# A change to a kernel

A Trainium2 kernel in raw Bass. Each change is traced through the code before it is run; then its result is given, and at the end why.

## The inputs

From the reference program:

~~~python
kernel_name = 'mk_decoder_preln_d1_seqx_r4_fae1e5'
~~~

The reference program's inputs, by name, type and shape:

~~~text
x: float32 [2, 1024, 256]
ctx_768: float32 [2, 154, 192]
L0_attn_Wq: float32 [256, 256]
L0_attn_bq: float32 [256]
L0_attn_Wk: float32 [256, 256]
L0_attn_bk: float32 [256]
L0_attn_Wv: float32 [256, 256]
L0_attn_bv: float32 [256]
L0_attn_Wo: float32 [256, 256]
L0_attn_bo: float32 [256]
L0_xattn_w_q: float32 [256, 1024]
L0_xattn_w_k: float32 [192, 1024]
L0_xattn_w_v: float32 [192, 1024]
L0_xattn_w_o: float32 [1024, 256]
L0_xattn_b_o: float32 [256]
L0_ffn_w_router: float32 [16, 256]
L0_ffn_gate_up_proj: float32 [16, 256, 1024]
L0_ffn_down_proj: float32 [16, 512, 256]
L0_ffn_w_gate: float32 [512, 256]
L0_ffn_w_up: float32 [512, 256]
L0_ffn_w_down: float32 [256, 512]
~~~

## The kernel

This version passes the check below. Parts that the changes do not touch are left out, as marked.

~~~python
from contextlib import ExitStack
import numpy as np
import concourse.bass as bass
from concourse import mybir
F32 = mybir.dt.float32
BF16 = mybir.dt.bfloat16
U32 = mybir.dt.uint32
I32 = mybir.dt.int32
ALU = mybir.AluOpType
ACT = mybir.ActivationFunctionType
AX = mybir.AxisListType
P = 128
B, S, C = 2, 1024, 256
CB = 4
CT = CB * P
NCH = B * S // CT
FC = C // P
NBLK = B * S // P
EPS = 1e-5
NEG = -1.0e30
H, HD = 16, 16
GH = 4
NG = B * H // GH
VW = 32
SELF_SCALE = HD ** -0.5
Q_PART = (0, 0, 0, 1, 1, 2)
K_PART = (0, 1, 2, 0, 1, 0)
NPROD = len(Q_PART)
RUNS = ((0, 3), (3, 2), (5, 1))
KROWS = NPROD * HD
KROWS_M = KROWS + 3
QB = S // P
STEPS = [(qc, kb) for qc in range(S // CT) for kb in [*range(qc * CB, (qc + 1) * CB), *range(qc * CB)]]
NST = len(STEPS)
UNITS = [(h, qb) for h in range(GH) for qb in (0,1,2,3,4,5,6,7)]
NU = len(UNITS)
UNITS_AT = {2: 4, 3: 4, 4: 4, 5: 4, 6: 4, 7: 4, 8: 4, 9: 4}
UNIT_STEPS = list(UNITS_AT)
assert sum(UNITS_AT.values()) == NU
SPLIT_STEP = UNIT_STEPS[-1] + 1
TURN_STEP = (CB + 1, 1)
TURNS = NU + 3
P_SLOTS, S_SLOTS = 8, 3
XH, XD = 16, 64
SK, CD = 154, 192
CK = CD // 2
PAIRS = XH // 2
PK = 2 * SK
KC = 103
NKC = 3
XI = XH * XD
XSCALE = XD ** -0.5
XU = PAIRS * CB
T_LAG, PV_LAG = 3, 5
E, F = 16, 512
FF = F // P
WS = 4
NT = 32
def bcast_rows(v):
    return v.rearrange("(o n) -> o n", o=1).to_broadcast((P, v.shape[0]))
def build(nc, x, ctxT, wq, bq, wk, bk, wv, bv, wo, bo, wqx, wkx, wvx, wox, box, wr, wgu, wdn, wsg, wsu, wsd, out):
    parts_d = nc.dram_tensor("qk_parts", (3, 2, B, C, S), BF16, kind="Internal").ap()
    vx_d = nc.dram_tensor("cross_values", (B, SK, XI), F32, kind="Internal").ap()
    xg_d = nc.dram_tensor("expert_rows_in", (NT * P, C), F32, kind="Internal").ap()
    yg_d = nc.dram_tensor("expert_rows_out", (NT * P, C), F32, kind="Internal").ap()
    with ExitStack() as ctx:
        def sb(name, shape, dt=F32, where=ctx):
            return where.enter_context(nc.sbuf_tensor(name, shape, dt))
        def sem(name):
            return ctx.enter_context(nc.semaphore(name))
        x_all = sb("x_all", [P, NBLK, C])
        ident = sb("ident", [P, P])
        identb = sb("identb", [P, P], BF16)
        maskq = sb("maskq", [P, P], BF16)
        maskk = sb("maskk", [P, P], BF16)
        before = sb("before", [P, P], BF16)
        onesb = sb("onesb", [P, P], BF16)
        xn_all = sb("xn_all", [P, NBLK, C])
        stats = sb("stats", [P, CB, 6])
        mv = sb("mv", [P, CB, 2])
# ... lines 81 to 87 left out
        wr_s = sb("wr_s", [P, FC, E])
        zeros = sb("zeros", [P, C])
        with ExitStack() as attn:
            y_tok = sb("y_tok", [P, NG // 2, QB, 2 * GH * HD], F32, attn)
# ... lines 92 to 128 left out
                xnT_all = sb("xnT_all", [P, FC, B * S], F32, late)
                wsg_s = sb("wsg_s", [P, FC, F], F32, late)
                wsu_s = sb("wsu_s", [P, FC, F], F32, late)
                wsd_s = sb("wsd_s", [P, FF, C], F32, late)
        with ExitStack() as moe:
            sgl = sb("sgl", [P, CT], F32, moe)
            shT = sb("shT", [P, FF, CT], F32, moe)
            lg_all = sb("lg_all", [P, NBLK, E], F32, moe)
            mx = sb("mx", [P, NBLK], F32, moe)
            emx = sb("emx", [P, NBLK], F32, moe)
            score = sb("score", [P, NBLK], F32, moe)
            em99 = sb("em99", [P, E], F32, moe)
            cand = sb("cand", [P, NBLK, E], F32, moe)
            pick = sb("pick", [P, NBLK], F32, moe)
            onehot = sb("onehot", [P, NBLK, E], F32, moe)
            onehotb = sb("onehotb", [P, NBLK, E], BF16, moe)
            steps128 = sb("steps128", [P, NBLK], F32, moe)
            over = sb("over", [P, E, NBLK], F32, moe)
            tiles = sb("tiles", [P, E], F32, moe)
            ones_e = sb("ones_e", [P, E], F32, moe)
            ends = sb("ends", [P, E], F32, moe)
            base_t = sb("base", [P, E], F32, moe)
            posf = sb("posf", [P, NBLK], F32, moe)
            pos = sb("pos", [P, NBLK], U32, moe)
            tno = sb("tno", [1, NT], F32, moe)
            passed = sb("passed", [1, NT, E], F32, moe)
            eotf = sb("eotf", [1, NT], F32, moe)
            eot = sb("eot", [1, NT], I32, moe)
            act_s = [sb(f"act{s}", [P, FF, P], F32, moe) for s in range(2)]
            hT = [sb(f"hT{s}", [P, FF, P], F32, moe) for s in range(2)]
            yo = [sb(f"yo{s}", [P, C], F32, moe) for s in range(2)]
            xgT = [sb(f"xgT{s}", [P, FC, P], F32, moe) for s in range(2)]
            xg = [sb(f"xg{s}", [P, C], F32, moe) for s in range(WS)]
            wgu_s = [sb(f"wgu{s}", [P, FC, 2 * F], F32, moe) for s in range(WS)]
            wdn_s = [sb(f"wdn{s}", [P, FF, C], F32, moe) for s in range(WS)]
        ps = ctx.enter_context(nc.psum_tensor("ps", [P, 8, 512], F32))
        passed_wait = {e: sem(f"passed_{e}") for e in ("dve", "pool", "pe")}
        def wait_apart(eng, name, which, value):
            eng.wait_ge(which, value)
            eng.sem_inc(passed_wait[name], 1)
        class Use:
            def __init__(self, n, slot):
                self.n, self.slot = n, slot
        def use_before(j):
            return Use(j, j % 2)
        def units_of(k):
            first = sum(n for kk, n in UNITS_AT.items() if kk < k)
            return range(first, first + UNITS_AT[k])
        def use_of(g, s, what, u=0, last=False):
            before_out = units_of(TURN_STEP[0])[-1] + 1
            j = {"unit": u + (u >= before_out), "out0": before_out, "max": NU + 1, "out1": NU + 2}[what]
            if last:
                j = {"out0": 0, "out1": 1}[what]
            return Use(g * TURNS + (NU + 1 + j), (NU + 1 + s * TURNS + j) % 2)
        MT_ALL = NU + 1 + (NG - 1) * TURNS + 2 + 2
        class Chain:
            def __init__(self, eng, name):
                self.eng, self.sem, self.base, self.n = eng, sem(name), 0, 0
            def add(self, ins):
                ins.then_inc(self.sem, 1)
                self.n += 1
            def wait(self):
                self.eng.wait_ge(self.sem, self.base + self.n)
            def wait_apart(self, name):
                wait_apart(self.eng, name, self.sem, self.base + self.n)
            def turn(self, i, per):
                self.start, self.per = self.base + self.n, per
                self.base, self.n = i * per + self.start, 0
            def turned(self, turns):
                assert self.n == self.per, (self.n, self.per)
                self.base, self.n = self.start + turns * self.per, 0
# ... lines 200 to 202 left out
        in_cross, in_shared = sem("in_cross"), sem("in_shared")
        zero_rows = sem("zero_rows")
        kx_ready, kx_act, kx_dve = sem("kx_ready"), sem("kx_act"), sem("kx_dve")
        vc_ready, vc_act, vc_dve, vc_out = sem("vc_ready"), sem("vc_act"), sem("vc_dve"), sem("vc_out")
        var_ready, rstd_ready, xn_ready = sem("var_ready"), sem("rstd_ready"), sem("xn_ready")
        t1_ready, xnT_ready = sem("t1_ready"), sem("xnT_ready")
        qk_ready, qk_taken, hi_ready, v_ready, v_taken = sem("qk_ready"), sem("qk_taken"), sem("hi_ready"), sem("v_ready"), sem("v_taken")
        qf_free, mid_ready, lo_ready = sem("qf_free"), sem("mid_ready"), sem("lo_ready")
        hi_out, mid_out, lo_out = sem("hi_out"), sem("mid_out"), sem("lo_out")
        bo_added = sem("bo_added")
        q_in = [sem(f"stack_in{s}") for s in range(2)]
        vp_ready = [sem(f"vp_ready{s}") for s in range(2)]
        shift_in = [sem(f"shift_in{s}") for s in range(2)]
        m_ready, m_taken = sem("m_ready"), sem("m_taken")
        shift_ready = sem("shift_ready")
        s_ready, p_ready, pv_done, o_copied = sem("s_ready"), sem("p_ready"), sem("pv_done"), sem("o_copied")
        ty_ready, yT_ready, wo_done, xn2_ready, box_added = sem("ty_ready"), sem("yT_ready"), sem("wo_done"), sem("xn2_ready"), sem("box_added")
        t2_ready, xnT2_ready = sem("t2_ready"), sem("xnT2_ready")
        vx_free, vx_in = sem("vx_free"), sem("vx_in")
        t3_ready, xnT3_ready = sem("t3_ready"), sem("xnT3_ready")
        var2_ready, rstd2_ready = sem("var2_ready"), sem("rstd2_ready")
        qx_ready, qx_taken = sem("qx_ready"), sem("qx_taken")
        sx_ready, mx_ready, ex_ready, px_ready = sem("sx_ready"), sem("mx_ready"), sem("ex_ready"), sem("px_ready")
        tx_ready, tx_act, tx_dve = sem("tx_ready"), sem("tx_act"), sem("tx_dve")
        ox_ready, ox_act, ox_dve = sem("ox_ready"), sem("ox_act"), sem("ox_dve")
        wox_done, x2_ready, xn3_ready, lg_ready = sem("wox_done"), sem("x2_ready"), sem("xn3_ready"), sem("lg_ready")
        mxl_ready, exp_ready, oh_ready, rank_ready, tno_ready = sem("mxl_ready"), sem("exp_ready"), sem("oh_ready"), sem("rank_ready"), sem("tno_ready")
        xs_ready, pos_ready, eot_ready, scattered = sem("xs_ready"), sem("pos_ready"), sem("eot_ready"), sem("scattered")
        gs_ready, us_ready, gs_silu, hs_ready, us_taken, ds_ready, ds_taken = (sem(n) for n in ("gs_ready", "us_ready", "gs_silu", "hs_ready", "us_taken", "ds_ready", "ds_taken"))
        w_in = [sem(f"w_in{s}") for s in range(WS)]
        xg_in = [sem(f"xg_in{s}") for s in range(WS)]
        te_ready, xgT_ready, ge_ready, ue_ready, silu_ready, he_ready, de_ready, yo_ready = (sem(n) for n in ("te_ready", "xgT_ready", "ge_ready", "ue_ready", "silu_ready", "he_ready", "de_ready", "yo_ready"))
        yo_out = [sem(f"yo_out{s}") for s in range(2)]
        gathered = [sem(f"gathered{n}") for n in range(4)]
        out_ready, stored = sem("out_ready"), sem("stored")
        block = ctx.enter_context(nc.Block())
        @block.sync
        def _(sp):
            def rows(w):
                return w.rearrange("(t p) n -> p t n", p=P)
            def load_context_and_weights():
                sp.dma_start(ctx_s[:], ctxT.rearrange("(t p) n -> p t n", p=CK)).then_inc(in_ctx, 16)
                sp.dma_start(wkx_s[:], wkx.rearrange("(t p) n -> p t n", p=CK)).then_inc(in_ctx, 16)
                sp.dma_start(wvx_s[:], wvx.rearrange("(t p) n -> p t n", p=CK)).then_inc(in_ctx, 16)
                sp.dma_start(x_all[:], x.rearrange("b (k p) c -> p (b k) c", p=P)).then_inc(in_x, 16)
                for n, w in enumerate((wq, wk, wv)):
                    sp.dma_start(wqkv[:, :, n, :], rows(w)).then_inc(in_qkv, 16)
                for n, b_ in enumerate((bq, bk)):
                    sp.dma_start(bqk[:, 2 * n:2 * n + 2], b_.rearrange("(t p) -> p t", p=P), allow_slow_non_contiguous=True).then_inc(in_qkv, 16)
                sp.dma_start(bv_s[:], bcast_rows(bv)).then_inc(in_qkv, 16)
                sp.dma_start(bo_s[:], bcast_rows(bo)).then_inc(in_rest, 16)
                sp.dma_start(box_s[:], bcast_rows(box)).then_inc(in_rest, 16)
                sp.dma_start(wo_s[:], rows(wo)).then_inc(in_rest, 16)
                sp.dma_start(wr_s[:], rows(wr)).then_inc(in_rest, 16)
                sp.wait_ge(ready_zero, 1)
                for t in range(NT):
                    sp.dma_start(xg_d[t * P:(t + 1) * P, :], zeros[:]).then_inc(zero_rows, 16)
            def store_parts(b, cc):
                c = b * 2 + cc
                for j, (ready, done) in enumerate(((hi_ready, hi_out), (mid_ready, mid_out), (lo_ready, lo_out))):
                    for qk in range(2):
                        dst = parts_d[j, qk, bass.ds(b, 1), :, bass.ds(cc * CT, CT)].rearrange("o (m p) t -> p (o m) t", p=P)
                        if qk == 0:
                            sp.wait_ge(ready, c + 1)
                        sp.dma_start(dst, qp[:, j, 2 * qk:2 * qk + 2, :]).then_inc(done, 16)
            def load_stacks(g, s):
                for part, st, qk in ((Q_PART, qst, 0), (K_PART, kst, 1)):
                    for j, n in RUNS:
                        if qk == 0:
                            src = parts_d[part[j]:part[j] + 1, qk].to_broadcast((n, B, C, S))
                        else:
                            src = parts_d[part[j]:part[j] + n, qk]
                        src = src.rearrange("a b (g d h) t -> a (b g) d (h t)", h=GH, d=HD)[:, bass.ds(g, 1)]
                        sp.dma_start(st[s][HD * j:HD * (j + n), :, :].rearrange("p h t -> p (h t)"),
                                     src.rearrange("a o d n -> a (o d) n")).then_inc(q_in[s], 16)
            def load_shift(g, s):
                sp.wait_ge(shift_ready, g + 1)
                for j in range(3):
                    sp.dma_start(qst[s][KROWS + j:KROWS + j + 1, :, :].rearrange("o h (b q) -> o (h b) q", q=P),
                                 nmp[:, j, :]).then_inc(shift_in[s], 16)
            load_context_and_weights()
            sp.wait_ge(vc_act, 4)
            sp.wait_ge(vc_dve, 4)
            sp.dma_start(vx_d.rearrange("b (k p) n -> p b k n", p=SK // 2), vtmp[:]).then_inc(vc_out, 16)
            sp.sem_inc(hi_out, 32)
            sp.sem_inc(mid_out, 32)
# ... lines 289 to 313 left out
            sp.wait_ge(vc_out, 16)
            with sp.Fori(0, B) as b:
                sp.wait_ge(vx_free, b + 1)
                src = vx_d[bass.ds(b, 1)].rearrange("o k (m h d) -> (o k) m h d", m=PAIRS, h=2)
                r = 2 * KC - SK
                for rows_, c, h, k0 in (((0, KC), 0, 0, 0), ((0, SK - KC), 1, 0, KC), ((SK - KC, KC), 1, 1, 0),
                                        ((0, SK - r), 2, 1, r)):
                    n = rows_[1] - rows_[0]
                    sp.dma_start(vx[rows_[0]:rows_[1], :, c, XD * h:XD * h + XD], src[k0:k0 + n, :, h, :]).then_inc(vx_in, 16)
                del r
            sp.wait_ge(eot_ready, 1)
            sp.wait_ge(scattered, 16 * NBLK)
            def load_tile(t, s):
                e = sp.value_load(eot[0:1, bass.ds(t, 1)], min_val=0, max_val=E - 1)
                row = sp.snap(t)
                sp.dma_start(xg[s][:], xg_d.rearrange("(t p) c -> t p c", p=P)[bass.ds(row, 1)].rearrange("o p c -> (o p) c")).then_inc(xg_in[s], 16)
                sp.dma_start(wgu_s[s][:], wgu[bass.ds(e, 1)].rearrange("o (t p) n -> p (o t) n", p=P)).then_inc(w_in[s], 16)
                sp.dma_start(wdn_s[s][:], wdn[bass.ds(e, 1)].rearrange("o (t p) n -> p (o t) n", p=P)).then_inc(w_in[s], 16)
            for s in range(WS):
                load_tile(s, s)
            with sp.Fori(1, NT // WS) as i:
                for s in range(WS):
                    sp.wait_ge(de_ready, i * WS + (s + 1 - WS))
                    load_tile(i * WS + s, s)
            for n in range(4):
                sp.wait_ge(out_ready, n + 1)
                sp.dma_start(out.rearrange("b (k p) c -> p (b k) c", p=P)[:, 4 * n:4 * n + 4, :], x_all[:, 4 * n:4 * n + 4, :]).then_inc(stored, 16)
            sp.wait_ge(stored, 64)
        @block.gpsimd
        def _(pool):
            chain = Chain(pool, "pool_chain")
            def do(ins):
                chain.add(ins)
                chain.wait()
            def tri(t, op, fill, base=0):
                return pool.affine_select(out=t[:], in_=t[:], compare_op=op, fill=fill, base=base,
                                          pattern=[[-1, P]], channel_multiplier=1)
            def powers(ready, done, turn):
                wait_apart(pool, "pool", ready, turn + 1)
                do(pool.tensor_scalar(vpe[:], mv[:, :, 1], EPS, None, ALU.add))
                pool.tensor_tensor(rstd[:], vpe[:], mhalf[:], ALU.pow).then_inc(done, 1)
            do(pool.memset(zeros[:], 0.0))
            pool.sem_inc(ready_zero, 1)
            do(pool.memset(ident[:], 0.0))
            do(tri(ident, ALU.not_equal, 1.0))
            do(pool.memset(identb[:], 0.0))
            do(tri(identb, ALU.not_equal, 1.0))
            pool.sem_inc(ready_const, 1)
            do(pool.memset(kx[:], 0.0))
            pool.sem_inc(ready_zero, 1)
            do(pool.memset(mhalf[:], -0.5))
            with pool.Fori(0, NCH) as c:
                chain.turn(c, 1)
                powers(var_ready, rstd_ready, c)
            chain.turned(NCH)
            do(pool.memset(maskq[:], 0.0))
            do(tri(maskq, ALU.is_ge, NEG))
            do(pool.memset(maskk[:], NEG))
            do(tri(maskk, ALU.is_gt, 0.0))
            do(pool.memset(before[:], 0.0))
            do(tri(before, ALU.is_ge, 1.0))
# ... lines 375 to 384 left out
            for k in range(NBLK):
                ins = pool.tensor_tensor(x_all[:, k, :], x_all[:, k, :], bo_s[:], ALU.add)
                chain.add(ins)
            chain.wait()
            pool.sem_inc(bo_added, 1)
            def copy_values(g, s):
                src = v_all[:].rearrange("p b g k n -> p (b g) k n")[:, bass.ds(g, 1)].rearrange("p o k (h d) -> p (o k) h d", h=GH)
                pool.tensor_copy(vp[s][:, :, :, 0:HD], src).then_inc(vp_ready[s], 1)
            pool.wait_ge(v_taken, NCH + 1)
            copy_values(0, 0)
            copy_values(1, 1)
            with pool.Fori(1, NG // 2) as i:
                for s in range(2):
                    pool.wait_ge(pv_done, i * (2 * NST) + ((s - 1) * NST + 2))
                    copy_values(i * 2 + s, s)
            pool.wait_ge(o_copied, 2 * NG + 1)
            do(pool.memset(px[:], 0.0))
            pool.sem_inc(vx_free, 1)
            for c in range(NCH):
                powers(var2_ready, rstd2_ready, c)
                pool.wait_ge(xn2_ready, c + 1)
                for k in range(c * CB, c * CB + CB):
                    chain.add(pool.tensor_tensor(x_all[:, k, :], x_all[:, k, :], box_s[:], ALU.add))
                chain.wait()
                pool.sem_inc(box_added, 1)
            with pool.Fori(0, NCH) as c:
                chain.turn(c, 1)
                powers(var2_ready, rstd2_ready, c + NCH)
            chain.turned(NCH)
            pool.wait_ge(ox_act, NCH * PAIRS // 2)
            pool.wait_ge(ox_dve, NCH * PAIRS // 2)
            do(pool.iota(em99[:], [[1, E]], base=-99, channel_multiplier=0, allow_small_or_imprecise_dtypes=True))
            do(pool.iota(steps128[:], [[P, NBLK]], base=0, channel_multiplier=0, allow_small_or_imprecise_dtypes=True))
            do(pool.iota(tno[:], [[1, NT]], base=0, channel_multiplier=0, allow_small_or_imprecise_dtypes=True))
            do(pool.memset(ones_e[:], 1.0))
            pool.sem_inc(tno_ready, 1)
            pool.wait_ge(zero_rows, 16 * NT)
            pool.wait_ge(pos_ready, 1)
            for k in range(NBLK):
                pool.wait_ge(xs_ready, k + 1)
                pool.indirect_dma_start(out=xg_d, out_offset=bass.IndirectOffsetOnAxis(ap=pos[:, k:k + 1], axis=0),
                                        in_=xn_all[:, k, :], in_offset=None).then_inc(scattered, 16)
            pool.wait_ge(scattered, 16 * NBLK)
            for s in range(2):
                pool.wait_ge(yo_out[s], 16 * (NT // 2 + 1))
            for k in range(NBLK):
                pool.indirect_dma_start(out=xn_all[:, k, :], out_offset=None, in_=yg_d,
                                        in_offset=bass.IndirectOffsetOnAxis(ap=pos[:, k:k + 1], axis=0)).then_inc(gathered[k // 4], 16)
        @block.scalar
        def _(act):
            act.sem_inc(p_ready, S_SLOTS)
            act.sem_inc(qk_taken, 1)
            act.wait_ge(ready_zero, 2)
            for m in range(PAIRS):
                act.wait_ge(kx_ready, m + 1)
                act.copy(kx[0:XD, :, m, 0:SK], ps[0:XD, m % 4, 0:B * SK].rearrange("p (b k) -> p b k", b=B)).then_inc(kx_act, 1)
            for n in range(0, 8, 2):
                act.wait_ge(vc_ready, n + 1)
                act.copy(vtmp[:, n // 4, n // 2 % 2, 0:512], ps[0:SK // 2, 4 + n % 4, :]).then_inc(vc_act, 1)
            act.wait_ge(in_qkv, 96)
            act.wait_ge(vc_out, 16)
            with act.Fori(0, NCH) as c:
                act.wait_ge(t1_ready, c + 1)
                act.copy(xnT[:], ps[:, 0:2, :]).then_inc(xnT_ready, 1)
                act.wait_ge(qf_free, c + 1)
                act.wait_ge(hi_out, c * 32 + 32)
                for n in range(4):
                    act.wait_ge(qk_ready, c * 4 + (n + 1))
                    act.activation(qf[:, n, :], ps[:, 2 + n, :], ACT.Identity, bias=bqk[:, n:n + 1])
                    ins = act.activation(qp[:, 0, n, :], ps[:, 2 + n, :], ACT.Identity, bias=bqk[:, n:n + 1])
                ins.then_inc(hi_ready, 1)
                act.wait_ge(hi_ready, c + 1)
                act.sem_inc(qk_taken, 1)
            def exps(g, k):
                qc, kb = STEPS[k]
                n = (qc + 1) * CT - max(qc * CT, kb * P)
                act.wait_ge(pv_done, g * NST + (k + 1))
                for h in range(GH):
                    v = k * GH + h
                    act.wait_ge(s_ready, g * (NST * GH) + (v + 1))
                    act.activation(probs[:, v % P_SLOTS, 0:n], ps[:, 4 + v % S_SLOTS, 0:n], ACT.Exp, scale=SELF_SCALE).then_inc(p_ready, 1)
# ... lines 466 to 468 left out
            def copy_output(g, qc):
                act.wait_ge(pv_done, g * NST + ((CB, NST)[qc] + 2))
                act.copy(osb[:, qc, :], ps[:, 7, :]).then_inc(o_copied, 1)
            def steps_from_2(g):
                for k in range(2, NST):
                    exps(g, k)
                    if k == CB:
                        copy_output(g, 0)
# ... lines 477 to 510 left out
                        act.wait_ge(mx_ready, c * XU + (u + 1))
                        for h in range(2):
                            ins = act.activation(px[:, u % 4, SK * h:SK * h + SK], ps[:, (0, 1, 4, 5)[u % 4], SK * h:SK * h + SK], ACT.Exp,
                                                 bias=nmx[:, u % 4, h:h + 1], accum_out=smx[:, u % 4, h:h + 1])
                        ins.then_inc(ex_ready, 1)
                    w = u - PV_LAG - 1
                    if w % CB == CB - 1 and w > 0 and w // CB % 2 == 0 and w // CB < PAIRS:
                        act.wait_ge(ox_ready, c * PAIRS + (w // CB + 1))
                        act.copy(qT[:, w // CB, :], ps[:, 2, :]).then_inc(ox_act, 1)
            def copy_turned(c):
                act.wait_ge(t3_ready, c + 1)
                act.copy(xnT_all[:, :, c * CT:(c + 1) * CT], ps[:, 4 + c % 2 * 2:6 + c % 2 * 2, :]).then_inc(xnT3_ready, 1)
            def silu_shared(c):
                for m in range(FF):
                    act.wait_ge(gs_ready, c * FF + (m + 1))
                    act.wait_ge(hs_ready, c * FF + (m + 1))
                    act.activation(sgl[:], ps[:, 2, :], ACT.Silu).then_inc(gs_silu, 1)
            for c in range(NCH - 1):
                copy_turned(c)
            silu_shared(0)
            copy_turned(NCH - 1)
            silu_shared(1)
            act.wait_ge(mxl_ready, 1)
            act.activation(emx[:], mx[:], ACT.Exp, scale=-1.0).then_inc(exp_ready, 1)
            with act.Fori(2, NCH) as c:
                silu_shared(c)
            for s in range(2):
                act.sem_inc(yo_out[s], 16)
            def put_rows(t, s, i1):
                act.wait_ge(de_ready, t + 1)
                act.wait_ge(yo_out[s], i1 * 16)
                act.copy(yo[s][:], ps[:, 6 + s, 0:C]).then_inc(yo_ready, 1)
                dst = yg_d.rearrange("(t p) c -> t p c", p=P)[bass.ds(t, 1)].rearrange("o p c -> (o p) c")
                act.wait_ge(yo_ready, t + 1)
                act.dma_start(dst, yo[s][:]).then_inc(yo_out[s], 16)
            def silu(t, s):
                act.wait_ge(ge_ready, t + 1)
                act.activation(act_s[s][:], ps[:, 2 + 2 * s, :].rearrange("p (f q) -> p f q", f=FF), ACT.Silu).then_inc(silu_ready, 1)
            silu(0, 0)
            with act.Fori(0, NT // 2 - 1) as i:
                silu(i * 2 + 1, 1)
                put_rows(i * 2, 0, i + 1)
                silu(i * 2 + 2, 0)
                put_rows(i * 2 + 1, 1, i + 1)
            silu(NT - 1, 1)
            put_rows(NT - 2, 0, NT // 2)
            put_rows(NT - 1, 1, NT // 2)
        @block.tensor
        def _(pe):
            def mm(out_, lhsT, rhs, start, stop):
                return pe.matmul(out_, lhsT, rhs, start=start, stop=stop, skip_group_check=True)
            pe.wait_ge(in_ctx, 48)
            for m in range(PAIRS):
                if m >= 4:
                    pe.wait_ge(kx_act, m - 3)
                    pe.wait_ge(kx_dve, m - 3)
                for t in range(2):
# ... lines 568 to 577 left out
            def turn_rows(src, bank, done):
                for k in range(CB):
                    for f in range(FC):
                        ins = pe.transpose(ps[:, bank + f, k * P:(k + 1) * P], src(k, f), ident[:])
                ins.then_inc(done, 1)
# ... lines 583 to 588 left out
            for c in range(NCH):
                pe.wait_ge(xn_ready, c + 1)
                turn_rows(lambda k, f: xn_all[:, c * CB + k, f * P:(f + 1) * P], 0, t1_ready)
                pe.wait_ge(xnT_ready, c + 1)
                pe.wait_ge(qk_taken, c + 1)
# ... lines 594 to 602 left out
            def max_unit(use, s, u):
                h, qb = UNITS[u]
                keys = (qb + 1) * P
                slot = 2 * use.slot
                pe.wait_ge(m_taken, use.n + 1)
                lhsT = qst[s][0:KROWS, h, qb * P:(qb + 1) * P]
                for k0 in range(0, keys, 512):
                    n = min(512, keys - k0)
                    mm(ps[:, slot + k0 // 512, 0:n], lhsT, kst[s][0:KROWS, h, k0:k0 + n], True, False)
                d = qb * P
                mm(ps[:, slot + d // 512, d % 512:d % 512 + P], identb[:], maskq[:], False, True).then_inc(m_ready, 1)
            def turn_max(use):
                pe.wait_ge(m_taken, use.n + 2)
                pe.transpose(ps[:, 2 * use.slot, 0:P], nmax[:], ident[:]).then_inc(m_ready, 1)
            def turn_output(use, g, qc):
                pe.wait_ge(o_copied, g * 2 + (qc + 2))
                pe.wait_ge(m_taken, use.n + 1)
                for k in range(CB):
                    ins = pe.transpose(ps[:, 2 * use.slot, k * P:(k + 1) * P], osb[:, qc, k * P:(k + 1) * P], ident[:])
                ins.then_inc(m_ready, 1)
# ... lines 623 to 636 left out
            def values(g, s, k):
                qc, kb = STEPS[k]
                q0 = max(qc * CT, kb * P)
                n = (qc + 1) * CT - q0
                if k in (0, CB):
                    pe.wait_ge(o_copied, g * 2 + (qc + 1))
                pe.wait_ge(p_ready, g * (NST * GH) + (k * GH + GH + S_SLOTS))
                for h in range(GH):
                    ins = mm(ps[VW * h:VW * h + VW, 7, q0 - qc * CT:CT], vp[s][:, kb, h, :], probs[:, (k * GH + h) % P_SLOTS, 0:n],
                             k in (0, CB), k in (CB - 1, NST - 1))
                ins.then_inc(pv_done, 1)
# ... lines 648 to 654 left out
            def first_steps(g, s, i1):
                pe.wait_ge(vp_ready[s], i1)
                pe.wait_ge(shift_in[s], i1 * 48)
                scores(g, s, 0)
# ... lines 659 to 664 left out
                        def some(h):
                            for u in units[len(units) * h // GH:len(units) * (h + 1) // GH]:
                                max_unit(use_of(g, s, "unit", u), 1 - s, u)
# ... lines 668 to 675 left out
            def turn_group(g, s, next_i1):
                steps_from_2(g, s, next_i1)
                first_steps(g + 1, 1 - s, next_i1)
                values(g, s, NST - 1)
                scores(g + 1, 1 - s, 1)
                turn_output(use_of(g, s, "out1"), g, 1)
                values(g + 1, 1 - s, 0)
# ... lines 683 to 695 left out
            def project(c):
                pe.wait_ge(yT_ready, c + 1)
                for k in range(CB):
                    for f in range(FC):
                        ins = mm(ps[:, 2 + c % 2 * 2 + k // 2, k % 2 * C:(k % 2 + 1) * C], yT[c % 2][:, f, k * P:(k + 1) * P], wo_s[:, f, :], f == 0, f == FC - 1)
                ins.then_inc(wo_done, 1)
            def turn_normed(c):
                pe.wait_ge(xn2_ready, c + 1)
                if c >= 1:
                    pe.wait_ge(xnT2_ready, c)
                turn_rows(lambda k, f: xn_all[:, c * CB + k, f * P:(f + 1) * P], 6, t2_ready)
            for c in range(NCH):
                b, qb = c // 2, c % 2 * CB
# ... lines 709 to 763 left out
            def turn_for_moe(c):
                pe.wait_ge(xn3_ready, c + 1)
                if c >= 2:
                    pe.wait_ge(xnT3_ready, c - 1)
                turn_rows(lambda k, f: xn_all[:, c * CB + k, f * P:(f + 1) * P], 4 + c % 2 * 2, t3_ready)
            def shared_expert(c):
                for m in range(FF):
# ... lines 771 to 778 left out
                pe.wait_ge(us_taken, c * FF + (FF + 1))
                pe.wait_ge(ds_taken, c + 1)
                for k in range(CB):
                    for m in range(FF):
# ... lines 783 to 799 left out
            for k in range(NBLK - 1):
                n = NBLK - 1 - k
                mm(ps[:, 0, (k + 1) * E:NBLK * E], onesb[:], onehotb[:, k:k + 1, :].to_broadcast((P, n, E)), False, k == NBLK - 2)
            for k in range(NBLK):
                ins = mm(ps[:, 1, 0:E], onesb[:], onehotb[:, k, :], k == 0, k == NBLK - 1)
# ... lines 805 to 807 left out
            def turn_tile(t, s, i1):
                pe.wait_ge(xg_in[s], i1 * 16)
                for f in range(FC):
                    ins = pe.transpose(ps[:, s % 2, f * P:(f + 1) * P], xg[s][:, f * P:(f + 1) * P], ident[:])
                ins.then_inc(te_ready, 1)
            def gate_up(t, s, i1):
                pe.wait_ge(w_in[s], i1 * 32)
                pe.wait_ge(xgT_ready, t + 1)
                for half, done in ((0, ge_ready), (1, ue_ready)):
                    for m in range(FF):
                        for f in range(FC):
                            ins = mm(ps[:, 2 + 2 * (s % 2) + half, m * P:(m + 1) * P], wgu_s[s][:, f, half * F + m * P:half * F + (m + 1) * P],
                                     xgT[s % 2][:, f, :], f == 0, f == FC - 1)
                    ins.then_inc(done, 1)
            def down(t, s):
                pe.wait_ge(he_ready, t + 1)
                for m in range(FF):
                    ins = mm(ps[:, 6 + s % 2, 0:C], hT[s % 2][:, m, :], wdn_s[s][:, m, :], m == 0, m == FF - 1)
                ins.then_inc(de_ready, 1)
            pe.wait_ge(ds_taken, NCH + 1)
            turn_tile(0, 0, 1)
            gate_up(0, 0, 1)
            turn_tile(1, 1, 1)
            def tile(t, s, i):
                gate_up(t + 1, (s + 1) % WS, i + 1 + (s + 1) // WS)
                down(t, s)
                turn_tile(t + 2, (s + 2) % WS, i + 1 + (s + 2) // WS)
            with pe.Fori(0, NT // WS - 1) as i:
                for s in range(WS):
                    tile(i * WS + s, s, i)
            i = NT // WS - 1
            for s in range(WS - 2):
                tile(i * WS + s, s, i)
            gate_up(NT - 1, WS - 1, NT // WS)
            down(NT - 2, WS - 2)
            down(NT - 1, WS - 1)
        @block.vector
        def _(dve):
            chain = Chain(dve, "dve_chain")
            def do(ins):
                chain.add(ins)
                chain.wait()
            def norm(block_of, out_of, var, rst, done, turn):
                for k in range(CB):
                    ins = dve.bn_stats(stats[:, k, :], block_of(k))
                    chain.add(ins)
                chain.wait_apart("dve")
                for k in range(CB):
                    ins = dve.bn_aggr(mv[:, k, :], stats[:, k, :])
                ins.then_inc(var, 1)
                dve.wait_ge(rst, turn + 1)
                for k in range(CB):
                    for o in out_of(k):
                        ins = dve.tensor_scalar(o, block_of(k), mv[:, k, 0:1], rstd[:, k:k + 1], ALU.subtract, ALU.mult)
                ins.then_inc(done, 1)
            dve.sem_inc(v_taken, 1)
# ... lines 864 to 876 left out
            with dve.Fori(0, NCH) as c:
                chain.turn(c, CB)
                norm(lambda k: x_all[:, bass.ds(c * CB + k, 1), :].rearrange("p o c -> p (o c)"),
                     lambda k: [xn_all[:, bass.ds(c * CB + k, 1), :].rearrange("p o c -> p (o c)")],
                     var_ready, rstd_ready, xn_ready, c)
            chain.turned(NCH)
            dve.wait_ge(in_qkv, 96)
            with dve.Fori(0, B) as b:
                with dve.Fori(0, S // CT) as cc:
                    c = b * 2 + cc
                    dve.wait_ge(hi_ready, c + 1)
                    chain.turn(c, 1)
                    do(dve.tensor_tensor(qr[:], qf[:], qp[:, 0], ALU.subtract))
                    dve.sem_inc(qf_free, 1)
# ... lines 891 to 896 left out
                    for k in range(CB):
                        ins = dve.tensor_tensor(v_all[:, bass.ds(b, 1), :, bass.ds(cc * CB + k, 1), :].rearrange("p o g q n -> p (o g) (q n)"),
                                                ps[:, 6 + k // 2, k % 2 * C:(k % 2 + 1) * C].rearrange("p (g n) -> p g n", g=GH),
                                                bv_s[:].rearrange("p (g n) -> p g n", g=GH), ALU.add)
                    ins.then_inc(v_taken, 1)
                    dve.wait_ge(lo_ready, c + 1)
            chain.turned(NCH)
            def take_max(use, u):
                h, qb = UNITS[u]
                keys = (qb + 1) * P
                slot = 2 * use.slot
                dve.wait_ge(m_ready, use.n + 1)
                dve.tensor_reduce(nmax[:, h * QB + qb:h * QB + qb + 1], ps[:, slot:slot + 2, :].rearrange("p a n -> p (a n)")[:, 0:keys], AX.X, ALU.max,
                                  negate=True).then_inc(m_taken, 1)
            def split_max(use):
                dve.wait_ge(m_ready, use.n + 1)
                t = ps[0:NU, 2 * use.slot, 0:P]
                do(dve.tensor_copy(nmp[:, 0, :], t))
                dve.tensor_tensor(nmr[:], t, nmp[:, 0, :], ALU.subtract).then_inc(m_taken, 1)
                dve.wait_ge(m_taken, use.n + 3)
                do(dve.tensor_copy(nmp[:, 1, :], nmr[:]))
                dve.tensor_tensor(nmp[:, 2, :], nmr[:], nmp[:, 1, :], ALU.subtract).then_inc(shift_ready, 1)
            def take_output(use, i, s, qc):
                dve.wait_ge(m_ready, use.n + 1)
                o = ps[:, 2 * use.slot, :].rearrange("p (k h w) -> p k h w", k=CB, h=GH)
                do(dve.reciprocal(rsum[:, qc], o[:, :, :, HD:HD + 1]))
                dst = y_tok[:, bass.ds(i, 1), qc * CB:(qc + 1) * CB, s * GH * HD:(s + 1) * GH * HD].rearrange("p o k (h d) -> p (o k) h d", h=GH)
                dve.tensor_tensor(dst, o[:, :, :, 0:HD], rsum[:, qc].to_broadcast((P, CB, GH, HD)), ALU.mult).then_inc(m_taken, 1)
            def steps_from_2(i, s, lookahead):
                g = i * 2 + s
                for k in range(2, NST):
                    if lookahead and k in UNIT_STEPS:
                        for u in units_of(k):
                            take_max(use_of(g, s, "unit", u), u)
                    if lookahead and k == SPLIT_STEP:
                        split_max(use_of(g, s, "max"))
                    if k == TURN_STEP[0]:
                        take_output(use_of(g, s, "out0", last=not lookahead), i, s, 0)
# ... lines 935 to 937 left out
            with dve.Fori(0, NG // 2 - 1) as i:
                chain.turn(i, 8)
                for s in range(2):
                    steps_from_2(i, s, True)
                    take_output(use_of(i * 2 + s, s, "out1"), i, s, 1)
            chain.turned(NG // 2 - 1)
            i = NG // 2 - 1
            steps_from_2(i, 0, True)
# ... lines 946 to 949 left out
            for c in range(NCH):
                dve.wait_ge(wo_done, c + 1)
                xc = x_all[:, c * CB:(c + 1) * CB, :]
                do(dve.tensor_tensor(xc, xc, ps[:, 2 + c % 2 * 2:4 + c % 2 * 2, :].rearrange("p a (k c) -> p (a k) c", k=2), ALU.add))
                norm(lambda k: x_all[:, c * CB + k, :], lambda k: [xn_all[:, c * CB + k, :]], var2_ready, rstd2_ready, xn2_ready, c)
            dve.wait_ge(vx_free, 1)
            with dve.Fori(0, NCH) as c:
                chain.turn(c, CB + 1 + XU)
                def rows(k):
                    return x_all[:, bass.ds(c * CB + k, 1), :].rearrange("p o c -> p (o c)")
                xc = x_all[:, bass.ds(c * CB, CB), :]
                for u in range(XU + PV_LAG + 2):
                    w = u - T_LAG - 1
# ... lines 963 to 968 left out
                    if u < XU:
                        dve.wait_ge(sx_ready, c * XU + (u + 1))
                        dve.tensor_reduce(nmx[:, u % 4, :], ps[:, (0, 1, 4, 5)[u % 4], 0:PK].rearrange("p (h k) -> p h k", h=2), AX.X, ALU.max,
                                          negate=True).then_inc(mx_ready, 1)
                    w = u - 1
                    if 0 <= w < XU:
                        dve.wait_ge(ex_ready, c * XU + (w + 1))
                        do(dve.reciprocal(rsx[:, w % 4, :], smx[:, w % 4, :]))
                        for h in range(2):
                            pp = px[:, w % 4, SK * h:SK * h + SK]
                            ins = dve.tensor_scalar(pp, pp, rsx[:, w % 4, h:h + 1], None, ALU.mult)
                        ins.then_inc(px_ready, 1)
                    w = u - PV_LAG - 1
# ... lines 982 to 985 left out
                dve.wait_ge(box_added, c + 1)
                chain.add(dve.tensor_tensor(xc, xc, ps[:, 0:2, :].rearrange("p a (k c) -> p (a k) c", k=2), ALU.add))
                chain.wait_apart("dve")
                dve.sem_inc(x2_ready, 1)
                norm(rows, lambda k: [xn_all[:, bass.ds(c * CB + k, 1), :].rearrange("p o c -> p (o c)")],
                     var2_ready, rstd2_ready, xn3_ready, c + NCH)
            chain.turned(NCH)
            dve.sem_inc(hs_ready, 1)
            dve.sem_inc(us_taken, 1)
            dve.sem_inc(ds_taken, 1)
            dve.sem_inc(gs_silu, 1)
            def gate_shared(c):
                for m in range(FF):
                    dve.wait_ge(gs_silu, c * FF + (m + 2))
                    dve.wait_ge(us_ready, c * FF + (m + 1))
                    dve.tensor_tensor(shT[:, m, :], sgl[:], ps[:, 3, :], ALU.mult).then_inc(us_taken, 1)
                    dve.wait_ge(us_taken, c * FF + (m + 2))
                    dve.sem_inc(hs_ready, 1)
                dve.wait_ge(ds_ready, c + 1)
                xc = x_all[:, bass.ds(c * CB, CB), :]
                do(dve.tensor_tensor(xc, xc, ps[:, 4:6, :].rearrange("p a (k c) -> p (a k) c", k=2), ALU.add))
                dve.sem_inc(ds_taken, 1)
            gate_shared(0)
            dve.wait_ge(tno_ready, 1)
# ... lines 1010 to 1012 left out
            def per_block(t):
                return t[:].rearrange("p (k o) -> p k o", o=1).to_broadcast(shape)
            def per_expert(t):
                return t[:].rearrange("p (o e) -> p o e", o=1).to_broadcast(shape)
            dve.tensor_reduce(mx[:], lg_all[:], AX.X, ALU.max).then_inc(mxl_ready, 1)
            dve.wait_ge(mxl_ready, 1)
            do(dve.tensor_tensor(cand[:], lg_all[:], per_block(mx), ALU.is_ge))
            do(dve.tensor_tensor(cand[:], cand[:], per_expert(em99), ALU.mult))
            do(dve.tensor_reduce(pick[:], cand[:], AX.X, ALU.min))
            do(dve.tensor_tensor(onehot[:], per_expert(em99), per_block(pick), ALU.is_equal))
            dve.tensor_copy(onehotb[:], onehot[:]).then_inc(oh_ready, 1)
            gate_shared(1)
            dve.wait_ge(rank_ready, 1)
            do(dve.tensor_tensor(over[:], ps[:, 1, 0:E].rearrange("p (e o) -> p e o", o=1).to_broadcast((P, E, NBLK)),
                                 steps128[:].rearrange("p (o k) -> p o k", o=1).to_broadcast((P, E, NBLK)), ALU.is_gt))
            do(dve.tensor_reduce(tiles[:], over[:], AX.X, ALU.add))
            do(dve.tensor_tensor_scan(ends[:], ones_e[:], tiles[:], 0.0, ALU.mult, ALU.add))
            do(dve.tensor_tensor(passed[:], ends[0:1, :].rearrange("p (o e) -> p o e", o=1).to_broadcast((1, NT, E)),
                                 tno[:].rearrange("p (t o) -> p t o", o=1).to_broadcast((1, NT, E)), ALU.is_le))
            do(dve.tensor_reduce(eotf[:], passed[:], AX.X, ALU.add))
            do(dve.tensor_scalar(eotf[:], eotf[:], float(E - 1), None, ALU.min))
            dve.tensor_copy(eot[:], eotf[:]).then_inc(eot_ready, 1)
            do(dve.tensor_tensor(base_t[:], ends[:], tiles[:], ALU.subtract))
            do(dve.tensor_scalar(base_t[:], base_t[:], float(P), None, ALU.mult))
            do(dve.tensor_tensor(cand[:], ps[:, 0, 0:NBLK * E].rearrange("p (k e) -> p k e", e=E), per_expert(base_t), ALU.add))
            do(dve.tensor_tensor(cand[:], cand[:], onehot[:], ALU.mult))
            do(dve.tensor_reduce(posf[:], cand[:], AX.X, ALU.add))
            dve.tensor_copy(pos[:], posf[:]).then_inc(pos_ready, 1)
            dve.wait_ge(exp_ready, 1)
            do(dve.tensor_scalar(score[:], emx[:], 1.0, None, ALU.add))
            do(dve.reciprocal(score[:], score[:]))
            for k in range(NBLK):
                dve.tensor_scalar(xn_all[:, k, :], xn_all[:, k, :], score[:, k:k + 1], None, ALU.mult).then_inc(xs_ready, 1)
            with dve.Fori(0, NCH - 2) as i:
                chain.turn(i, 1)
                gate_shared(i + 2)
            chain.turned(NCH - 2)
            def take_rows(t, s):
                dve.wait_ge(te_ready, t + 1)
                dve.tensor_copy(xgT[s][:], ps[:, s, 0:C].rearrange("p (f q) -> p f q", f=FC)).then_inc(xgT_ready, 1)
            def gated(t, s):
                dve.wait_ge(silu_ready, t + 1)
                dve.wait_ge(ue_ready, t + 1)
                dve.tensor_tensor(hT[s][:], act_s[s][:], ps[:, 3 + 2 * s, :].rearrange("p (f q) -> p f q", f=FF), ALU.mult).then_inc(he_ready, 1)
            take_rows(0, 0)
            gated(0, 0)
            take_rows(1, 1)
            with dve.Fori(0, NT // 2 - 1) as i:
                gated(i * 2 + 1, 1)
                take_rows(i * 2 + 2, 0)
                gated(i * 2 + 2, 0)
                take_rows(i * 2 + 3, 1)
            gated(NT - 1, 1)
            for n in range(4):
                dve.wait_ge(gathered[n], 64)
                xc = x_all[:, 4 * n:4 * n + 4, :]
                dve.tensor_tensor(xc, xc, xn_all[:, 4 * n:4 * n + 4, :], ALU.add).then_inc(out_ready, 1)
_OUT = ("out_dram", (B, S, C))
def kernel(**inputs):
    import concourse.bacc as bacc
    from concourse.bass_utils import run_bass_kernel_spmd
    def a(name):
        return np.asarray(inputs[name])
    def by_group(w):
        return w.reshape(-1, H // GH, GH, HD).swapaxes(-1, -2).reshape(w.shape)
    arrays = {
        "x": a("x"), "ctxT": a("ctx_768").transpose(2, 0, 1).reshape(CD, B * SK),
        "wq": by_group(a("L0_attn_Wq")), "bq": by_group(a("L0_attn_bq")),
        "wk": by_group(a("L0_attn_Wk")), "bk": by_group(a("L0_attn_bk")),
        "wv": a("L0_attn_Wv"), "bv": a("L0_attn_bv"), "wo": a("L0_attn_Wo"), "bo": a("L0_attn_bo"),
        "wqx": a("L0_xattn_w_q"), "wkx": a("L0_xattn_w_k"), "wvx": a("L0_xattn_w_v"), "wox": a("L0_xattn_w_o"), "box": a("L0_xattn_b_o"),
        "wr": a("L0_ffn_w_router").T, "wgu": a("L0_ffn_gate_up_proj"), "wdn": a("L0_ffn_down_proj"),
        "wsg": a("L0_ffn_w_gate").T, "wsu": a("L0_ffn_w_up").T, "wsd": a("L0_ffn_w_down").T,
    }
    arrays = {k: np.ascontiguousarray(v) for k, v in arrays.items()}
    nc = bacc.Bacc("TRN2", target_bir_lowering=False, num_devices=1)
    aps = {k: nc.dram_tensor(k + "_dram", v.shape, mybir.dt.from_np(v.dtype), kind="ExternalInput").ap() for k, v in arrays.items()}
    out = nc.dram_tensor(_OUT[0], _OUT[1], F32, kind="ExternalOutput").ap()
    build(nc, **aps, out=out)
    r = run_bass_kernel_spmd(nc, [{k + "_dram": v for k, v in arrays.items()}], core_ids=[0])
    return np.asarray(r.results[0][_OUT[0]])
~~~

## The check

Each version is built for the chip and then run in the instruction-level simulator with its race detector on. The run must end, and the outputs must be finite and agree with the reference within bounds. A version can fail by a data race, a semaphore race, a deadlock, NaN or inf, wrong values, a read of memory that it has not written, or a refusal by the build. The simulator fills memory that was never written with NaN and refuses most reads of bytes that still belong to an earlier tile. The race detector takes semaphore waits and drains, with what follows from them, as order. Queue order serves between TensorE's matmuls and transposes, except in the row-tile case below; on another engine it does not order a compute instruction's write after an earlier compute instruction's read, whatever the distance. It also counts as data races, when nothing orders them, two engines on one PSUM bank and 32-partition quadrant, reads included; two matmuls from different row tiles of one tiling mode into one bank and quadrant; and two Pool instructions in which different Q7 cores both read or both write the same 16 partitions, the cores being counted from each operand's start partition. A wait on an engine's compute instruction covers its earlier compute instructions. Most reads of SBUF or PSUM bytes last written under another tensor's name are refused, padding included.

## Change 1, to the kernel above

~~~diff
--- before.py
+++ after.py
@@ -154,6 +154,9 @@
             passed = sb("passed", [1, NT, E], F32, moe)
             eotf = sb("eotf", [1, NT], F32, moe)
             eot = sb("eot", [1, NT], I32, moe)
+            used = sb("used", [1, NT], F32, moe)
+            usedn = sb("usedn", [1, 2], F32, moe)
+            filled = sb("filled", [1, 2], I32, moe)
             act_s = [sb(f"act{s}", [P, FF, P], F32, moe) for s in range(2)]
             hT = [sb(f"hT{s}", [P, FF, P], F32, moe) for s in range(2)]
             yo = [sb(f"yo{s}", [P, C], F32, moe) for s in range(2)]
@@ -234,6 +237,7 @@
         te_ready, xgT_ready, ge_ready, ue_ready, silu_ready, he_ready, de_ready, yo_ready = (sem(n) for n in ("te_ready", "xgT_ready", "ge_ready", "ue_ready", "silu_ready", "he_ready", "de_ready", "yo_ready"))
         yo_out = [sem(f"yo_out{s}") for s in range(2)]
         gathered = [sem(f"gathered{n}") for n in range(4)]
+        filled_ready = sem("filled_ready")
         out_ready, stored = sem("out_ready"), sem("stored")
         block = ctx.enter_context(nc.Block())
         @block.sync
@@ -424,9 +428,11 @@
                 pool.wait_ge(xs_ready, k + 1)
                 pool.indirect_dma_start(out=xg_d, out_offset=bass.IndirectOffsetOnAxis(ap=pos[:, k:k + 1], axis=0),
                                         in_=xn_all[:, k, :], in_offset=None).then_inc(scattered, 16)
+            pool.wait_ge(filled_ready, 1)
             pool.wait_ge(scattered, 16 * NBLK)
             for s in range(2):
-                pool.wait_ge(yo_out[s], 16 * (NT // 2 + 1))
+                n = pool.value_load(filled[0:1, s:s + 1], min_val=16 * (NT // 4 + 1), max_val=16 * (NT // 2 + 1))
+                pool.wait_ge(yo_out[s], n)
             for k in range(NBLK):
                 pool.indirect_dma_start(out=xn_all[:, k, :], out_offset=None, in_=yg_d,
                                         in_offset=bass.IndirectOffsetOnAxis(ap=pos[:, k:k + 1], axis=0)).then_inc(gathered[k // 4], 16)
@@ -1038,6 +1044,10 @@
             do(dve.tensor_tensor(cand[:], cand[:], onehot[:], ALU.mult))
             do(dve.tensor_reduce(posf[:], cand[:], AX.X, ALU.add))
             dve.tensor_copy(pos[:], posf[:]).then_inc(pos_ready, 1)
+            do(dve.tensor_tensor(used[:], ends[0:1, E - 1:E].to_broadcast((1, NT)), tno[:], ALU.is_gt))
+            do(dve.tensor_reduce(usedn[:], used[:].rearrange("o (i s) -> o s i", s=2), AX.X, ALU.add))
+            do(dve.tensor_scalar(usedn[:], usedn[:], 16.0, 16.0, ALU.mult, ALU.add))
+            dve.tensor_copy(filled[:], usedn[:]).then_inc(filled_ready, 1)
             dve.wait_ge(exp_ready, 1)
             do(dve.tensor_scalar(score[:], emx[:], 1.0, None, ALU.add))
             do(dve.reciprocal(score[:], score[:]))
~~~

### Trace

1. The hunks, in order.
- Hunk 1 adds three SBUF tensors in the `moe` scope: `used` [1, 32] F32, `usedn` [1, 2] F32, `filled` [1, 2] I32. Later `moe` tensors move up by a few hundred bytes.
- Hunk 2 adds the semaphore `filled_ready`.
- Hunk 3 makes Pool wait on `filled_ready`, and replaces the constant 272 in the `yo_out[s]` wait with a value loaded from `filled`, declared to lie in [144, 272].
- Hunk 4 adds four DVE instructions after the `pos` copy, which compute `filled` from `ends` and `tno`.

2. New operands. All are in SBUF on partition 0, so the two inputs of the `is_gt` start in the same quadrant. `used` viewed as "o s i" is [1, 2, 16], and reducing X gives [1, 2], the shape of `usedn`. The growth is small, so no space sum is needed.

3. Who writes before the first read? `ends` comes from `do(dve.tensor_tensor_scan(...))`, and `tno` is behind `dve.wait_ge(tno_ready, 1)`. `used`, `usedn` and `filled` are each written whole under their own name, and each producer is inside `do(...)`. Pool reads `filled` after `pool.wait_ge(filled_ready, 1)`. Do the bytes alias attention tensors still in use? They are written after `mxl_ready` and `rank_ready`, at the same point as `posf` and `pos` of the same scope, once routing has consumed the attention results. The unchained `pos` copy touches none of the new tensors. The three extra `do` calls lie outside any `chain.turn`, and `turn` recomputes `start` from `base + n`, so the chain counts stay consistent.

4. The value. Let T = `ends[0, 15]`, the total of used tiles. T is the sum over 16 experts of ceil(count/128) for 2048 tokens, so 16 ≤ T ≤ 31. `used[t]` is 1 for t < T. Then `usedn[0]` = ceil(T/2), `usedn[1]` = floor(T/2), and `filled` = 16·usedn + 16. For T = 16 both are 144, which equals `16 * (NT // 4 + 1)`. For T = 31 they are 272 and 256. The declared range holds. T = 32 is impossible: the ceilings sum to at most (2048 + 16·127)/128 = 31.9. So `filled[1]` ≤ 256 on every input.

5. Does the count cover the used tiles? `act.sem_inc(yo_out[s], 16)` starts each semaphore at 16, and tile t = 2j + s adds 16 through `act.dma_start(dst, yo[s][:]).then_inc(yo_out[s], 16)`. With T = 24, `filled` = [208, 208]: 12 stores per slot, tiles 0 to 23. Every `pos` is below 128·T, so the gathered rows are written. No deadlock arises, because ACT still stores all 32 tiles.

6. Can different increments meet the wait? `put_rows` does `act.wait_ge(yo_out[s], i1 * 16)` before the next store on that slot. For i1 = 1 it waits for 16, for i1 = 13 it waits for 208, and for i1 = 16 it waits for 256. Only one DMA is in flight per semaphore, so 208 is reached only by the full landing of store 12. The semaphore suspicion closes there.

7. What runs beside the gathers now? With T = 24, tiles 24 to 31 are still processed. ACT's `act.dma_start(dst, yo[s][:])` writes rows 3072 to 4095 of `yg_d`. Pool's gather is `indirect_dma_start(out=xn_all[:, k, :], ..., in_=yg_d, ...)`, whose source operand is the whole tensor. The old wait for 272 on both slots put every store before the gathers. Now the store of tile 31, at the least, has no wait before them, since `filled[1]` ≤ 256, and ACT never waits on `gathered`. The Trainium skill's page "DMA: Bandwidth & Descriptors" says only the completion semaphore orders a DMA read after a DMA write. The rows actually indexed are below 128·T, so the bytes moved are disjoint from those the late stores write. Whether the detector counts the declared operand or only the indexed rows, the Trainium skill does not say.

8. The gather's destination. `xn_all` is read by the scatters, closed by `pool.wait_ge(scattered, 16 * NBLK)`. The `shared_expert` body is partly left out. Expert tile 0 follows `pe.wait_ge(ds_taken, NCH + 1)`, and Pool waits for at least 8 stores per slot, so all shared work comes first. The final `x_all` add is still behind `gated(NT - 1, 1)` and `gathered[n]`. At the end, `stored` no longer implies the last `yg_d` stores have landed, but those rows feed nothing.

9. Weighing. Values, ranges, semaphores and progress all close. The only open item is the gather from `yg_d` beside the stores of the unused tiles. Tile 31's store is unordered with it on every schedule, but the indexed rows are disjoint, and `pool.wait_ge(yo_out[s], n)` covers every row that `pos` can name. The bytes touched differ. The forecast is a narrow pass, with a data race on `yg_d` as the alternative if the whole source operand is counted.

Verdict before the run: it passes the check (chance of passing: 57 in 100).

### Result

The version failed with a semaphore race.

~~~text
SemaphoreRace: The program ends on core 0 but no engine of the core is ordered after these semaphore increments. Wait for each on core 0 before the program ends (a plain Pool drain also waits for Pool's own DMAs):
  semaphore $210 yo_out0: Activation (I-1699) (incremented it to 272)
  semaphore $211 yo_out1: Activation (I-1704) (incremented it to 272)
~~~

## Trying a fix

The message names the last increment of each store semaphore: `yo_out0` and `yo_out1`, both brought to 272 by Activation. The count is the seed of 16 plus 16 stores of 16, so these are tiles 30 and 31. `put_rows` waits for `i1 * 16`, at most 256, so ACT orders itself only after the earlier stores. The old Pool wait for 272 covered both last ones. The line `pool.wait_ge(yo_out[s], n)` removed that cover: `filled[1]` is at most 256, and `filled[0]` stays below 272 unless T is 31. Step 8 saw the late stores and dismissed them because their rows feed nothing, yet their completions still need a waiter. A repair can wait for 272 on both semaphores before the program ends, without holding the gathers back. ACT, after its last `put_rows`, is the issuer and gates no gather.

~~~diff
--- before.py
+++ after.py
@@ -562,4 +562,6 @@
             put_rows(NT - 2, 0, NT // 2)
             put_rows(NT - 1, 1, NT // 2)
+            for s in range(2):
+                act.wait_ge(yo_out[s], 16 * (NT // 2 + 1))
         @block.tensor
         def _(pe):
~~~

Each semaphore reaches exactly 272 once its sixteen stores land, so the two waits end and order ACT after both reported increments. Both waits end, so no deadlock is added, and Pool still starts its gathers at the loaded counts. No memory or semaphore is added. The remaining risk is a data race on `yg_d` between the gathers and the unused tiles' stores, if the whole source operand is counted; the run that reached the end without naming it makes that less likely. Chance of passing: 90 in 100.

The patched version passed the check.

The pass confirms the missing waiter and the check found no second fault behind it, though the patched version was not run on a chip. The patch cures the fault: ACT now stays until both last stores have landed. The gathers still start at the loaded counts, so nothing of the change is given up. SP's end, after `sp.wait_ge(stored, 64)`, would be another place for the two waits.

## Why change 1 failed

The rule that decides the case comes from the check's message: every semaphore increment by a DMA needs some engine ordered after it before the program ends, whether or not its data is used. Before the change, `pool.wait_ge(yo_out[s], 16 * (NT // 2 + 1))` met that rule for the final stores of both slots, besides guarding the gathers. What an unobserved store would do at the end of a program on a chip is left unsettled by these runs.

The trace in hindsight. Step 8 assumed that only the data of an unwaited DMA matters and did not ask who observes its increment. Step 6 tested only whether different increments could meet a wait, then declared "The semaphore suspicion closes there."

The facts were already on the page: step 4 had `filled[1]` ≤ 256 and step 6 had ACT's last wait at 256, against a final count of 272. Listing every printed wait on `yo_out` would have shown none sure to reach 272.

The alternative in step 9, a data race on `yg_d`, was not what the message reported. The patched version still gathers with `yg_d` as its source and no wait for the stores of the unused tiles, and it passed, so that overlap did not fail the check. Step 9 repeated the error of steps 6 and 8 with "Values, ranges, semaphores and progress all close."

Step 3 also misstates that each producer is inside `do(...)`: the copy into `filled` is not. It is covered by `filled_ready` instead, so nothing follows from the slip. The numbers in steps 4 to 6 recount correctly.

To carry over. When a wait for a DMA semaphore's full count is removed, lowered or made data-dependent, list the remaining waits on that semaphore and check that some engine is still ordered after the last increment before the program ends, even if the last transfers feed nothing. A wait for the final value gives that order; for Pool's own DMAs the message also accepts a plain Pool drain.
